# A change to a kernel

A Trainium2 kernel in Tile for eight cores. Each change is traced through the code before it is run; then its result is given, and at the end why.

## The inputs

From the reference program:

~~~python
kernel_name = 'mk_prb_d1_jaxref_r8_6e9a6e'
~~~

The reference program's inputs, by name, type and shape, before any split over the cores:

~~~text
L0_attn_x: bfloat16 [16, 256, 256]
L0_attn_wq: bfloat16 [256, 256]
L0_attn_wk: bfloat16 [256, 256]
L0_attn_wv: bfloat16 [256, 256]
L0_attn_wo: bfloat16 [256, 256]
L0_attn_fq1_w: bfloat16 [16, 16]
L0_attn_fq1_b: bfloat16 [16]
L0_attn_fq2_w: bfloat16 [16, 16]
L0_attn_fq2_b: bfloat16 [16]
L0_attn_fk1_w: bfloat16 [16, 16]
L0_attn_fk1_b: bfloat16 [16]
L0_attn_fk2_w: bfloat16 [16, 16]
L0_attn_fk2_b: bfloat16 [16]
L0_attn_norm_w: bfloat16 [16]
L0_ffn_router_w: bfloat16 [8, 256]
L0_ffn_gate_w: bfloat16 [8, 512, 256]
L0_ffn_up_w: bfloat16 [8, 512, 256]
L0_ffn_down_w: bfloat16 [8, 256, 512]
~~~

## The kernel

This version passes the check below.

~~~python
from contextlib import ExitStack
from concourse import mybir
BF = mybir.dt.bfloat16
F32 = mybir.dt.float32
ALU = mybir.AluOpType
ACTF = mybir.ActivationFunctionType
AX = mybir.AxisListType
ENG = mybir.EngineType
ALL = ("core_a", "core_b", "hbm")
GROUPS = [list(range(8))]
CAP = 128
def input_shard_spec():
    return {
        "L0_attn_x": (ALL, None, None),
        "L0_ffn_gate_w": (ALL, None, None),
        "L0_ffn_up_w": (ALL, None, None),
        "L0_ffn_down_w": (ALL, None, None),
    }
def kernel(tc, ins, outs):
    nc = tc.nc
    V, S, G, T = nc.vector, nc.scalar, nc.gpsimd, nc.tensor
    x, out = ins["L0_attn_x"], outs[0]
    with tc.sbuf_pool(name="cst", bufs=1) as cp, tc.sbuf_pool(name="rot", bufs=2) as rp, tc.psum_pool(
        name="ps", bufs=4
    ) as pp, ExitStack() as es:
        order = es.enter_context(ExitStack())
        order.enter_context(tc.manual_schedule(engines={ENG.PE, ENG.DVE, ENG.Activation, ENG.Pool, ENG.SP}))
        def mm(shape, dt=F32):
            return pp.tile(shape, dt, name="mm", tag="mm", bufs=7)
        def sb(name, shape, dt=BF):
            return cp.tile(shape, dt, name=name)
        gw = sb("gw", [128, 4, 256])
        uw = sb("uw", [128, 4, 256])
        dw = sb("dw", [128, 2, 512])
        xs = sb("xs", [128, 4, 256])
        wn = sb("wn", [128, 4, 2, 256])
        fw = sb("fw", [16, 4, 16])
        fb = sb("fb", [16, 5])
        rw = sb("rw", [8, 256])
        nc.sync.dma_start(
            out=xs[:].rearrange("p (b s) d -> p b s d", b=2), in_=x[:, :, :].rearrange("b (s p) d -> p b s d", p=128)
        )
        S.dma_start(out=uw[:], in_=ins["L0_ffn_up_w"][0].rearrange("(a p) h -> p a h", p=128))
        nc.sync.dma_start(out=gw[:], in_=ins["L0_ffn_gate_w"][0].rearrange("(a p) h -> p a h", p=128))
        nc.sync.dma_start(out=rw[:], in_=ins["L0_ffn_router_w"][:, :])
        for i, n in enumerate(["fq1", "fq2", "fk1", "fk2"]):
            nc.sync.dma_start(out=fw[:, i, :], in_=ins[f"L0_attn_{n}_w"][:, :])
        for i, n in ((2, "wv"), (1, "wk"), (0, "wq"), (3, "wo")):
            (nc.sync if i == 3 else S).dma_start(
                out=wn[:, i], in_=ins[f"L0_attn_{n}"][:, :].rearrange("(a p) d -> p a d", p=128)
            )
        ones = sb("ones", [128, 128])
        ident = sb("ident", [128, 128])
        rep = sb("rep", [16, 128])
        bd = sb("bd", [128, 128])
        bdq = sb("bdq", [128, 128])
        cmask = sb("cmask", [128, 64])
        upper = sb("upper", [128, 128])
        em4 = sb("em4", [128, 4], F32)
        emask = sb("emask", [128, 2], F32)
        lmask = sb("lmask", [128, 8, 8], F32)
        mhalf = sb("mhalf", [128, 32], F32)
        slot = sb("slot", [128, CAP])
        V.memset(ones[:], 1.0)
        V.memset(mhalf[:], -0.5)
        V.memset(em4[:], 1.0)
        V.memset(lmask[:], 1.0)
        def asel(o, i, pat, op, base, cm):
            G.affine_select(out=o, in_=i, pattern=pat, compare_op=op, fill=0.0, base=base, channel_multiplier=cm)
        asel(ident[:], ones[:], [[1, 128]], ALU.is_equal, 0, -1)
        G.dma_start(out=dw[:], in_=ins["L0_ffn_down_w"][0].rearrange("(a p) h -> p a h", p=128))
        for i, n in enumerate(["fq1_b", "fq2_b", "fk1_b", "fk2_b", "norm_w"]):
            G.dma_start(out=fb[:, i : i + 1], in_=ins[f"L0_attn_{n}"][:].unsqueeze(1))
        asel(rep[:], ones[0:16, :], [[0, 8], [1, 16]], ALU.is_equal, 0, -1)
        def late_constants():
            asel(bd[:], ones[:], [[-16, 8], [0, 16]], ALU.is_ge, 0, 1)
            asel(bd[:], bd[:], [[16, 8], [0, 16]], ALU.is_ge, 15, -1)
            asel(lmask[:], lmask[:], [[1, 8], [-1, 8]], ALU.is_gt, 0, 0)
            asel(upper[:], ones[:], [[1, 128]], ALU.is_gt, 0, -1)
            G.iota(slot[:], pattern=[[1, CAP]], base=1, channel_multiplier=0, allow_small_or_imprecise_dtypes=True)
            asel(em4[:], em4[:], [[-32, 4]], ALU.is_ge, 0, 1)
            asel(em4[:], em4[:], [[32, 4]], ALU.is_ge, 15, -1)
            for a in range(2):
                asel(cmask[a * 64 : a * 64 + 64, :], ones[a * 64 : a * 64 + 64, 0:64], [[1, 64]], ALU.is_ge, 0, -1)
        gum = sb("gum", [128, 4, 512])
        dm = sb("dm", [128, 4, 256])
        gua = sb("gua", [128, 8, 4, 512])
        da = sb("da", [128, 8, 4, 256])
        osb = sb("osb", [128, 4, 256])
        oall = [sb(f"oall{i}", [128, 8, 256]) for i in range(8)]
        most = sb("most", [16, 1], F32)
        mosts = sb("mosts", [16, 8, 1], F32)
        def busy(n):
            ps = mm([128, 128])
            for _ in range(n):
                T.matmul(ps[:], lhsT=ones[:], rhs=ones[:], start=True, stop=True)
        st = sb("st", [128, 4, 6], F32)
        mv = sb("mv", [128, 4, 2], F32)
        rs = sb("rs", [128, 4], F32)
        nm = sb("nm", [128, 4], F32)
        nr = sb("nr", [128, 4], F32)
        xn = sb("xn", [128, 4, 256])
        xT = sb("xT", [128, 2, 512])
        xnT = sb("xnT", [128, 2, 512])
        rwT = sb("rwT", [128, 2, 8])
        sw = sb("sw", [128, 8], F32)
        lg = sb("lg", [128, 4, 8], F32)
        pr = sb("pr", [128, 4, 8], F32)
        wk = sb("wk", [128, 4, 8], F32)
        wkb = sb("wkb", [128, 4, 8])
        keep = sb("keep", [128, 4, 8])
        slots = sb("slots", [128, 4, 8])
        mx = sb("mx", [128, 4], F32)
        sm = sb("sm", [128, 4], F32)
        gt = sb("gt", [128, 4, 8, 8], F32)
        eq = sb("eq", [128, 4, 8, 8], F32)
        def transposed(dst, src, eng):
            for k in range(2):
                ps = mm([128, 512], BF)
                for t in range(4):
                    T.transpose(ps[:, t * 128 : t * 128 + 128], src[:, t, k * 128 : k * 128 + 128], ident[:])
                eng[k](dst[:, k, :], ps[:])
        busy(22)
        for t in range(4):
            V.bn_stats(st[:, t, :], xs[:, t, :])
        for t in range(4):
            V.bn_aggr(mv[:, t, :], st[:, t, :])
        V.tensor_scalar_add(rs[:], mv[:, :, 1], 1e-5)
        G.tensor_tensor(out=rs[:], in0=rs[:], in1=mhalf[:, 0:4], op=ALU.pow)
        V.tensor_scalar_mul(nm[:], mv[:, :, 0], -1.0)
        transposed(xT, xs, (S.copy, V.tensor_copy))
        for w, src in enumerate((gw, uw)):
            for k in range(2):
                ps = mm([128, 512], BF)
                for a in range(4):
                    T.transpose(ps[:, a * 128 : a * 128 + 128], src[:, a, k * 128 : k * 128 + 128], ident[:])
                (V.tensor_copy if k else S.copy)(gum[:, w * 2 + k, :], ps[:])
        for c in range(2):
            ps = mm([128, 2, 256], BF)
            for a in range(2):
                for k in range(2):
                    T.transpose(
                        ps[:, a, k * 128 : k * 128 + 128],
                        dw[:, k, (2 * c + a) * 128 : (2 * c + a) * 128 + 128],
                        ident[:],
                    )
            (V.tensor_copy if c else S.copy)(dm[:, 2 * c : 2 * c + 2, :], ps[:])
        cc = es.enter_context(
            tc.collective(
                replica_groups=GROUPS, shared_outs=[gua[:], da[:], mosts[:]] + [o[:] for o in oall], sems=11
            )
        )
        def gather(dst, src, sem):
            i = cc.remote_dma_broadcast_einops(dst, src, remote_sem=sem, repeat="R p f -> S p R f")
            cc.wait_inc(sem, i, acquire=[dst])
        gather(gua[:].rearrange("p r a f -> p r (a f)"), gum[:].rearrange("p a f -> p (a f)"), cc.sems[0])
        gather(da[:].rearrange("p r a f -> p r (a f)"), dm[:].rearrange("p a f -> p (a f)"), cc.sems[1])
        ps = mm([128, 2, 8], BF)
        for k in range(2):
            T.transpose(ps[:, k, :], rw[:, k * 128 : k * 128 + 128], ident[0:8, 0:8])
        V.tensor_copy(rwT[:], ps[:])
        busy(6)
        psw = mm([128, 8])
        for k in range(2):
            T.matmul(psw[:], lhsT=ones[:], rhs=rwT[:, k], start=k == 0, stop=k == 1)
        psl = mm([128, 4, 8])
        for t in range(4):
            for k in range(2):
                T.matmul(psl[:, t], lhsT=xT[:, k, t * 128 : t * 128 + 128], rhs=rwT[:, k], start=k == 0, stop=k == 1)
        V.tensor_copy(sw[:], psw[:])
        def wide(a):
            return a.unsqueeze(2).broadcast_to([128, 4, 8])
        def center():
            for t in range(4):
                V.scalar_tensor_tensor(lg[:, t], sw[:], nm[:, t : t + 1], psl[:, t], op0=ALU.mult, op1=ALU.add)
        def choose(b):
            ts = slice(2 * b, 2 * b + 2)
            p, g, q = pr[:, ts], gt[:, ts], eq[:, ts]
            pj = p.unsqueeze(2).broadcast_to([128, 2, 8, 8])
            pe = p.unsqueeze(3).broadcast_to([128, 2, 8, 8])
            lm = lmask[:].unsqueeze(1).broadcast_to([128, 2, 8, 8])
            return [
                lambda: V.tensor_tensor(out=q, in0=pj, in1=pe, op=ALU.is_equal),
                lambda: V.tensor_tensor(out=g, in0=pj, in1=pe, op=ALU.is_gt),
                lambda: V.tensor_tensor(out=q, in0=q, in1=lm, op=ALU.mult),
                lambda: V.tensor_tensor(out=g, in0=g, in1=q, op=ALU.add),
                lambda: V.tensor_tensor(out=g, in0=g, in1=pj, op=ALU.mult),
                lambda: V.tensor_reduce(out=wk[:, ts], in_=g, axis=AX.X, op=ALU.add),
                lambda: V.tensor_single_scalar(keep[:, ts], wk[:, ts], 0.9, op=ALU.is_le),
                lambda: enlist(b),
                lambda: V.tensor_tensor(out=wkb[:, ts], in0=keep[:, ts], in1=p, op=ALU.mult),
            ]
        def enlist(b):
            ps = mm([128, 2, 8])
            for t in range(2):
                T.matmul(ps[:, t], lhsT=upper[:], rhs=keep[:, 2 * b + t], start=True, stop=t == 0)
            T.matmul(ps[:, 1], lhsT=ones[:], rhs=keep[:, 2 * b], start=False, stop=True)
            ts = slice(2 * b, 2 * b + 2)
            V.scalar_tensor_tensor(slots[:, ts], ps[:], 1.0, keep[:, ts], op0=ALU.add, op1=ALU.mult)
        chain = iter(
            [
                center,
                lambda: V.tensor_tensor(out=lg[:], in0=lg[:], in1=wide(rs[:]), op=ALU.mult),
                lambda: V.tensor_reduce(out=mx[:], in_=lg[:], axis=AX.X, op=ALU.max),
                lambda: V.tensor_tensor(out=lg[:], in0=lg[:], in1=wide(mx[:]), op=ALU.subtract),
                lambda: S.activation(pr[:], lg[:], ACTF.Exp),
                lambda: V.tensor_reduce(out=sm[:], in_=pr[:], axis=AX.X, op=ALU.add),
                lambda: V.reciprocal(sm[:], sm[:]),
                lambda: V.tensor_tensor(out=pr[:], in0=pr[:], in1=wide(sm[:]), op=ALU.mult),
                *choose(0),
                *choose(1),
            ]
        )
        def router(n):
            for _ in range(n):
                next(chain)()
        frep = sb("frep", [16, 4, 8, 16])
        fbd = sb("fbd", [128, 4, 128])
        bias = sb("bias", [128, 5], F32)
        wt = sb("wt", [128, 5, 2, 256])
        wot = sb("wot", [128, 2, 256])
        q = sb("q", [128, 2, 512])
        kk = sb("kk", [128, 2, 512])
        qeo = sb("qeo", [128, 2, 2, 512])
        kt = sb("kt", [128, 4, 256])
        def fold(i):
            wi, f = ((0, 0), (0, 1), (1, 2), (1, 3), (2, None))[i]
            ps = mm([128, 2, 256])
            for k in range(2):
                for g in range(2):
                    T.matmul(
                        ps[:, k, g * 128 : g * 128 + 128],
                        lhsT=wn[:, wi, g, k * 128 : k * 128 + 128],
                        rhs=ident[:] if f is None else fbd[:, f],
                        start=True,
                        stop=True,
                    )
            S.copy(wt[:, i], ps[:])
        def project(dst, b, g):
            pa, pb = mm([128, 512]), mm([128, 512])
            for pt, i in ((pa, b), (pb, b + 1)):
                for k in range(2):
                    T.matmul(
                        pt[:],
                        lhsT=wt[:, i, k, g * 128 : g * 128 + 128],
                        rhs=xnT[:, k, :],
                        start=k == 0,
                        stop=k == 1,
                    )
            t1 = rp.tile([128, 512], BF, name="t1")
            S.activation(t1[:], pa[:], ACTF.Identity, bias=bias[:, b : b + 1])
            V.scalar_tensor_tensor(dst[:, g], pb[:], bias[:, b + 1 : b + 2], t1[:], op0=ALU.add, op1=ALU.mult)
        def values(t):
            ps = mm([128, 16, 16])
            for k in range(2):
                T.matmul(ps[:], lhsT=xnT[:, k, t * 128 : t * 128 + 128], rhs=wt[:, 4, k], start=k == 0, stop=k == 1)
            S.copy(vb[0:64, t, :, 0, :], ps[0:64])
            S.copy(vb[64:128, t, :, 1, :], ps[64:128])
        over = sb("over", [1, 1], mybir.dt.int32)
        def longest():
            ps = mm([16, 2, 8])
            for t in range(4):
                T.matmul(ps[:, t // 2], lhsT=ones[:, 0:16], rhs=keep[:, t], start=t % 2 == 0, stop=t % 2 == 1)
            V.tensor_reduce(out=most[:], in_=ps[:], axis=AX.XY, op=ALU.max)
            gather(mosts[:], most[:], cc.sems[10])
        def overflow():
            V.tensor_reduce(out=over[:], in_=mosts[0:1], axis=AX.XY, op=ALU.max)
        hot = sb("hot", [128, 4, 8, CAP])
        spread = sb("spread", [CAP, 4, 8, 128])
        xe = sb("xe", [128, 2, 8, 2, CAP])
        ws = sb("ws", [CAP, 2, 8], F32)
        def mark(ids, t):
            V.tensor_tensor(
                out=hot[:, t],
                in0=ids[:].unsqueeze(1).broadcast_to([128, 8, CAP]),
                in1=slots[:, t].unsqueeze(2).broadcast_to([128, 8, CAP]),
                op=ALU.is_equal,
            )
        def route_x(b, e):
            ps = mm([128, 2, 2, CAP])
            for d in range(2):
                for k in range(2):
                    for t in range(2):
                        T.matmul(
                            ps[:, d, k],
                            lhsT=xn[:, 2 * b + t, k * 128 : k * 128 + 128],
                            rhs=hot[:, 2 * b + t, e + d],
                            start=t == 0,
                            stop=t == 1,
                        )
            (V.tensor_copy if e % 4 == 2 else S.copy)(xe[:, b, e : e + 2], ps[:])
        def route_w(b):
            ps = mm([CAP, 8])
            for e in range(8):
                for t in range(2):
                    T.matmul(
                        ps[:, e : e + 1],
                        lhsT=hot[:, 2 * b + t, e],
                        rhs=wkb[:, 2 * b + t, e : e + 1],
                        start=t == 0,
                        stop=t == 1,
                    )
            V.tensor_copy(ws[:, b], ps[:])
        def route_y(b):
            for t in range(2 * b, 2 * b + 2):
                ps = mm([CAP, 8, 128], BF)
                for e in range(8):
                    T.transpose(ps[:, e], hot[:, t, e], ident[:])
                (V.tensor_copy if t % 2 else S.copy)(spread[:, t], ps[:])
        oT = sb("oT", [128, 2, 512])
        kvs = sb("kvs", [128, 2, 2, 3, 128])
        sT = sb("sT", [128, 2, 4, 2, 2, 2, 64])
        def states(b):
            for g in range(2):
                ps = mm([128, 3, 8, 16])
                for j in range(3):
                    for i in range(j + 1):
                        t, a = 2 * b + i // 2, i % 2
                        T.matmul(
                            ps[:, j],
                            lhsT=kt[:, t, g * 128 : g * 128 + 128],
                            rhs=vb[:, t, g * 8 : g * 8 + 8, a, :],
                            start=i == 0,
                            stop=i == j,
                        )
                V.tensor_tensor(
                    out=kvs[:, b, g],
                    in0=ps[:].rearrange("p j h e -> p j (h e)"),
                    in1=bd[:].unsqueeze(1).broadcast_to([128, 3, 128]),
                    op=ALU.mult,
                )
        def scores(b, half):
            pss = {r: mm([128, 2, 2, 2, 64]) for r in (2 * half, 2 * half + 1)}
            for tt in range(2):
                for g in range(2):
                    for a in range(2):
                        c0 = (2 * b + tt) * 128 + a * 64
                        for r in pss:
                            T.matmul(
                                pss[r][a * 64 : a * 64 + 64, tt, g],
                                lhsT=kk[r * 32 : r * 32 + 32, g, c0 : c0 + 64],
                                rhs=qeo[r * 32 : r * 32 + 32, g, :, c0 : c0 + 64],
                                start=True,
                                stop=True,
                            )
            for r in pss:
                V.tensor_tensor(
                    out=sT[:, b, r].rearrange("p a b c f -> p (a b c) f"),
                    in0=pss[r][:].rearrange("p a b c f -> p (a b c) f"),
                    in1=cmask[:].unsqueeze(1).broadcast_to([128, 8, 64]),
                    op=ALU.mult,
                )
        def heads(b):
            po = mm([128, 2, 16, 16])
            for tt in range(2):
                rows = po[tt * 64 : tt * 64 + 64]
                t = 2 * b + tt
                first = True
                for a in range(2):
                    j = 2 * tt + a
                    if j == 0:
                        continue
                    for g in range(2):
                        c0 = t * 128 + a * 64
                        T.matmul(
                            rows[:, a, g * 8 : g * 8 + 8],
                            lhsT=q[:, g, c0 : c0 + 64],
                            rhs=kvs[:, b, g, j - 1],
                            start=first,
                            stop=False,
                            skip_group_check=True,
                        )
                        first = False
                for h in range(16):
                    p, par = h // 2, h % 2
                    T.matmul(
                        rows[:, :, h, :],
                        lhsT=sT[:, b, p % 4, tt, p // 4, par, :],
                        rhs=vb[:, t, h],
                        start=False,
                        stop=h == 15,
                        skip_group_check=True,
                    )
            sq = rp.tile([128, 32, 16], F32, name="sq")
            ob = rp.tile([128, 32, 16], F32, name="ob")
            ms = rp.tile([128, 32], F32, name="ms")
            on = rp.tile([128, 2, 256], BF, name="on")
            pv = po[:].rearrange("p a h e -> p (a h) e")
            S.activation(sq[:], pv, ACTF.Square, scale=0.25)
            S.copy(ob[:], pv)
            V.tensor_reduce(out=ms[:], in_=sq[:], axis=AX.X, op=ALU.add)
            V.tensor_scalar_add(ms[:], ms[:], 1e-5)
            G.tensor_tensor(out=ms[:], in0=ms[:], in1=mhalf[:], op=ALU.pow)
            G.tensor_tensor(
                out=on[:].rearrange("p a (h e) -> p (a h) e", e=16),
                in0=ob[:],
                in1=ms[:].unsqueeze(2).broadcast_to([128, 32, 16]),
                op=ALU.mult,
            )
            return on
        def turn(b, on):
            ps = mm([128, 2, 2, 128], BF)
            for k in range(2):
                for a in range(2):
                    T.transpose(ps[:, k, a], on[:, a, k * 128 : k * 128 + 128], ident[:])
            for k in range(2):
                dst = oT[:, k, b * 256 : b * 256 + 256].rearrange("p (t a c) -> p a t c", t=2, a=2)
                V.tensor_copy(dst, ps[:, k].rearrange("p a (t c) -> p a t c", t=2))
        def hidden(b, e):
            pg, pu = mm([128, 4, CAP]), mm([128, 4, CAP])
            for pt, o in ((pg, 0), (pu, 2)):
                for i in range(4):
                    for k in range(2):
                        T.matmul(
                            pt[:, i],
                            lhsT=gua[:, e, o + k, i * 128 : i * 128 + 128],
                            rhs=xe[:, b, e, k],
                            start=k == 0,
                            stop=k == 1,
                        )
            sg = rp.tile([128, 4, CAP], BF, name="sg")
            h = rp.tile([128, 4, CAP], BF, name="h", bufs=4)
            S.activation(sg[:], pg[:], ACTF.Silu)
            V.tensor_tensor(out=h[:], in0=pu[:], in1=sg[:], op=ALU.mult)
            return h
        def down(b, e, h):
            py = mm([CAP, 256])
            for i in range(4):
                T.matmul(py[:], lhsT=h[:, i], rhs=da[:, e, i], start=i == 0, stop=i == 3)
            y = rp.tile([CAP, 256], BF, name="y", bufs=5)
            S.activation(y[:], py[:], ACTF.Copy, scale=ws[:, b, e : e + 1])
            return y
        def scatter(b, e, y, acc):
            for t in range(2):
                T.matmul(
                    acc[:, t],
                    lhsT=spread[:, 2 * b + t, e],
                    rhs=y[:],
                    start=e == 0 and t == 0,
                    stop=e == 7,
                    skip_group_check=True,
                )
        def experts(b, after=()):
            acc = pp.tile([128, 2, 256], F32, name="acc", tag="acc", bufs=1)
            hs, ys = {}, {}
            back, lag = (2, 4) if after and b == 0 else (1, 2)
            for i in range(8 + lag):
                if i < 8:
                    hs[i] = hidden(b, i)
                if 0 <= i - back < 8:
                    ys[i - back] = down(b, i - back, hs[i - back])
                if 0 <= i - lag:
                    scatter(b, i - lag, ys[i - lag], acc)
                for at, fn in after:
                    if at == i:
                        fn(acc)
            return acc
        def silu_table():
            one = sb("one", [1, 1], F32)
            S.activation(one[:], ones[0:1, 0:1], ACTF.Silu)
        def center_x(t):
            if t == 2:
                S.activation(xn[:, t], xs[:, t], ACTF.Identity, bias=nr[:, t : t + 1], scale=rs[:, t : t + 1])
            else:
                (G if t == 3 else V).tensor_scalar(
                    xn[:, t], xs[:, t], nm[:, t : t + 1], rs[:, t : t + 1], op0=ALU.add, op1=ALU.mult
                )
        vb = sb("vb", [128, 4, 16, 2, 16])
        V.tensor_copy(frep[:], fw[:].unsqueeze(2).broadcast_to([16, 4, 8, 16]))
        router(1)
        fold(4)
        psf = mm([128, 4, 128])
        for i in range(4):
            T.matmul(psf[:, i], lhsT=frep[:, i].rearrange("p a b -> p (a b)"), rhs=rep[:], start=True, stop=True)
        busy(30)
        V.tensor_tensor(out=nr[:], in0=nm[:], in1=rs[:], op=ALU.mult)
        for t in (3, 2, 0):
            center_x(t)
        late_constants()
        G.memset(vb[:], 0.0)
        router(2)
        router(2)
        silu_table()
        center_x(1)
        V.tensor_tensor(
            out=fbd[:, 1:4], in0=psf[:, 1:4], in1=bd[:].unsqueeze(1).broadcast_to([128, 3, 128]), op=ALU.mult
        )
        router(1)
        V.tensor_scalar_mul(bdq[:], bd[:], 0.25)
        router(1)
        transposed(xnT, xn, (S.copy, V.tensor_copy))
        router(1)
        V.tensor_tensor(out=fbd[:, 0], in0=psf[:, 0], in1=bdq[:], op=ALU.mult)
        fold(2)
        fold(3)
        router(4)
        ps = mm([128, 5])
        T.matmul(ps[:], lhsT=rep[:], rhs=fb[:], start=True, stop=True)
        V.tensor_copy(bias[:], ps[:])
        router(1)
        V.tensor_scalar_mul(bias[:, 0:1], bias[:, 0:1], 0.25)
        router(2)
        project(kk, 2, 0)
        router(1)
        mark(slot, 0)
        router(1)
        mark(slot, 1)
        values(0)
        values(1)
        project(kk, 2, 1)
        values(2)
        values(3)
        fold(0)
        fold(1)
        V.tensor_reduce(out=emask[:, 0:1], in_=em4[:], axis=AX.X, op=ALU.add)
        V.tensor_scalar(emask[:, 1:2], emask[:, 0:1], -1.0, 1.0, op0=ALU.mult, op1=ALU.add)
        def queries(g):
            project(q, 0, g)
            for par in range(2):
                V.tensor_scalar_mul(qeo[:, g, par], q[:, g], emask[:, par : par + 1])
        def keys(t):
            ps = mm([128, 2, 256], BF)
            for d in range(2):
                for g in range(2):
                    c0 = (t + d) * 128
                    T.transpose(ps[:, d, g * 128 : g * 128 + 128], kk[:, g, c0 : c0 + 128], ident[:])
            (V.tensor_copy if t else S.copy)(kt[:, t : t + 2], ps[:])
        for e in range(0, 8, 2):
            route_x(0, e)
        route_w(0)
        def weights_o():
            ps = mm([128, 2, 256], BF)
            for k in range(2):
                for o in range(2):
                    T.transpose(ps[:, k, o * 128 : o * 128 + 128], wn[:, 3, o, k * 128 : k * 128 + 128], ident[:])
            S.activation(wot[:], ps[:], ACTF.Copy, scale=bias[:, 4:5])
        on = {}
        def attend(b):
            on[b] = heads(b)
        ov = out[:, :, :].rearrange("(r b) (s p) d -> p b r s d", r=8, p=128)
        def project_out(b, acc, first):
            for t in range(2):
                for k in range(2):
                    T.matmul(
                        acc[:, t],
                        lhsT=oT[:, k, (2 * b + t) * 128 : (2 * b + t) * 128 + 128],
                        rhs=wot[:, k],
                        start=first and k == 0 and t == 0,
                        stop=False,
                        skip_group_check=True,
                    )
                T.matmul(
                    acc[:, t], lhsT=ident[:], rhs=xs[:, 2 * b + t], start=False, stop=first, skip_group_check=True
                )
        part = sb("part", [128, 2, 256], F32)
        def finish_first():
            ps = mm([128, 2, 256])
            project_out(0, ps, True)
            V.tensor_tensor(out=osb[:, 0:2], in0=ps[:], in1=part[:], op=ALU.add)
            for t in range(2):
                send(t, t)
        def send(t, o):
            gather(oall[o][:], osb[:, t], cc.sems[2 + o])
            for r in range(2):
                nc.sync.dma_start(
                    out=ov[:, t // 2, 4 * r : 4 * r + 4, t % 2], in_=oall[o][:, 4 * r : 4 * r + 4]
                )
        acc = experts(
            0,
            (
                (0, lambda _: queries(0)),
                (0, lambda _: router(3)),
                (1, lambda _: queries(1)),
                (1, lambda _: keys(0)),
                (1, lambda _: router(4)),
                (2, lambda _: route_y(0)),
                (2, lambda _: router(2)),
                (2, lambda _: keys(2)),
                (3, lambda _: mark(slot, 2)),
                (3, lambda _: states(0)),
                (4, lambda _: mark(slot, 3)),
                (4, lambda _: scores(0, 0)),
                (5, lambda _: scores(0, 1)),
                (5, lambda _: route_x(1, 0)),
                (6, lambda _: attend(0)),
                (6, lambda _: states(1)),
                (7, lambda _: scores(1, 0)),
                (7, lambda _: route_x(1, 2)),
                (8, lambda _: scores(1, 1)),
                (8, lambda _: route_w(1)),
                (9, lambda _: attend(1)),
                (9, lambda _: route_x(1, 4)),
            ),
        )
        S.copy(part[:], acc[:])
        acc = experts(
            1,
            (
                (0, lambda _: route_x(1, 6)),
                (0, lambda _: weights_o()),
                (1, lambda _: route_y(1)),
                (2, lambda _: turn(0, on[0])),
                (2, lambda _: longest()),
                (3, lambda _: finish_first()),
                (4, lambda _: turn(1, on[1])),
                (5, lambda acc: project_out(1, acc, False)),
                (6, lambda _: overflow()),
            ),
        )
        V.tensor_copy(osb[:, 2], acc[:, 0])
        S.copy(osb[:, 3], acc[:, 1])
        for t in range(2, 4):
            send(t, t)
        rv = nc.values_load(over[:], min_val=0, max_val=256, skip_runtime_bounds_check_because="a list counts 256 tokens")
        order.close()
        with tc.If(rv > CAP):
            for n in range(1, 2):
                rest = sb(f"rest{n}", [128, CAP])
                V.tensor_scalar_add(rest[:], slot[:], float(n * CAP))
                for b in range(2):
                    for t in range(2):
                        mark(rest, 2 * b + t)
                    for e in range(0, 8, 2):
                        route_x(b, e)
                    route_w(b)
                    route_y(b)
                    acc = experts(b)
                    V.tensor_tensor(
                        out=osb[:, 2 * b : 2 * b + 2], in0=acc[:], in1=osb[:, 2 * b : 2 * b + 2], op=ALU.add
                    )
            for t in range(4):
                send(t, 4 + t)
~~~

## The check

Each version is built for the chip and then run in the instruction-level simulator with its race detector on. The run must end, and the outputs must be finite and agree with the reference within bounds. A version can fail by a data race, a semaphore race, a deadlock, NaN or inf, wrong values, a read of memory that it has not written, or a refusal by the build. The simulator fills memory that was never written with NaN and refuses most reads of bytes that still belong to an earlier tile. Tile gives a tile its slot at its first write; tiles of one tag take their slots in the order in which the code first writes them, while other ready work may be reordered; a deadlock over slots is found when the kernel is built. The race detector takes semaphore waits and drains, with what follows from them, as order. Queue order serves between TensorE's matmuls and transposes, except in the row-tile case below; on another engine it does not order a compute instruction's write after an earlier compute instruction's read, whatever the distance. It also counts as data races, when nothing orders them, two engines on one PSUM bank and 32-partition quadrant, reads included; two matmuls from different row tiles of one tiling mode into one bank and quadrant; and two Pool instructions in which different Q7 cores both read or both write the same 16 partitions, the cores being counted from each operand's start partition. A wait on an engine's compute instruction covers its earlier compute instructions. Most reads of SBUF or PSUM bytes last written under another tensor's name are refused, padding included.

## Change 1, to the kernel above

~~~diff
--- before.py
+++ after.py
@@ -61,6 +61,7 @@
         lmask = sb("lmask", [128, 8, 8], F32)
         mhalf = sb("mhalf", [128, 32], F32)
         slot = sb("slot", [128, CAP])
+        pslot = sb("pslot", [CAP, 1], F32)
         V.memset(ones[:], 1.0)
         V.memset(mhalf[:], -0.5)
         V.memset(em4[:], 1.0)
@@ -78,6 +79,7 @@
             asel(lmask[:], lmask[:], [[1, 8], [-1, 8]], ALU.is_gt, 0, 0)
             asel(upper[:], ones[:], [[1, 128]], ALU.is_gt, 0, -1)
             G.iota(slot[:], pattern=[[1, CAP]], base=1, channel_multiplier=0, allow_small_or_imprecise_dtypes=True)
+            G.iota(pslot[:], pattern=[[0, 1]], base=1, channel_multiplier=1, allow_small_or_imprecise_dtypes=True)
             asel(em4[:], em4[:], [[-32, 4]], ALU.is_ge, 0, 1)
             asel(em4[:], em4[:], [[32, 4]], ALU.is_ge, 15, -1)
             for a in range(2):
@@ -190,6 +192,16 @@
                 lambda: enlist(b),
                 lambda: V.tensor_tensor(out=wkb[:, ts], in0=keep[:, ts], in1=p, op=ALU.mult),
             ]
+        slotT = sb("slotT", [16, 2, 128])
+        rows = [nc.dram_tensor(f"slot_rows{b}", [16, 128], BF) for b in range(2)]
+        every = sb("every", [CAP, 2, 16, 128])
+        def tell(b):
+            ps = mm([16, 128], BF)
+            T.transpose(ps[:], slots[:, 2 * b : 2 * b + 2].rearrange("p t e -> p (t e)"), ident[:])
+            V.tensor_copy(slotT[:, b], ps[:])
+            row = rows[b]
+            nc.sync.dma_start(out=row[:, :], in_=slotT[:, b])
+            nc.sync.dma_start(out=every[:, b], in_=row[:, :].unsqueeze(0).broadcast_to([CAP, 16, 128]))
         def enlist(b):
             ps = mm([128, 2, 8])
             for t in range(2):
@@ -301,12 +313,15 @@
                         stop=t == 1,
                     )
             V.tensor_copy(ws[:, b], ps[:])
-        def route_y(b):
-            for t in range(2 * b, 2 * b + 2):
-                ps = mm([CAP, 8, 128], BF)
-                for e in range(8):
-                    T.transpose(ps[:, e], hot[:, t, e], ident[:])
-                (V.tensor_copy if t % 2 else S.copy)(spread[:, t], ps[:])
+        def route_y(b, shift=0.0):
+            V.tensor_scalar(
+                spread[:, 2 * b : 2 * b + 2].rearrange("p t e c -> p (t e) c"),
+                every[:, b],
+                pslot[:],
+                shift,
+                op0=ALU.subtract,
+                op1=ALU.is_equal,
+            )
         oT = sb("oT", [128, 2, 512])
         kvs = sb("kvs", [128, 2, 2, 3, 128])
         sT = sb("sT", [128, 2, 4, 2, 2, 2, 64])
@@ -503,6 +518,7 @@
         project(kk, 2, 0)
         router(1)
         mark(slot, 0)
+        tell(0)
         router(1)
         mark(slot, 1)
         values(0)
@@ -573,11 +589,12 @@
                 (1, lambda _: queries(1)),
                 (1, lambda _: keys(0)),
                 (1, lambda _: router(4)),
-                (2, lambda _: route_y(0)),
                 (2, lambda _: router(2)),
+                (2, lambda _: tell(1)),
                 (2, lambda _: keys(2)),
                 (3, lambda _: mark(slot, 2)),
                 (3, lambda _: states(0)),
+                (3, lambda _: route_y(0)),
                 (4, lambda _: mark(slot, 3)),
                 (4, lambda _: scores(0, 0)),
                 (5, lambda _: scores(0, 1)),
@@ -623,7 +640,7 @@
                     for e in range(0, 8, 2):
                         route_x(b, e)
                     route_w(b)
-                    route_y(b)
+                    route_y(b, float(n * CAP))
                     acc = experts(b)
                     V.tensor_tensor(
                         out=osb[:, 2 * b : 2 * b + 2], in0=acc[:], in1=osb[:, 2 * b : 2 * b + 2], op=ALU.add
~~~

### Trace

1. The hunks, in order.
 - Constant `pslot` [128,1] F32, in pool `cp` with one buffer.
 - A Pool `iota` in `late_constants` that fills `pslot`.
 - `slotT` [16,2,128] BF, two DRAM tensors `slot_rows0/1` [16,128], `every` [128,2,16,128] BF, and `tell(b)`: one PE transpose into an `mm` tile, one DVE copy, two SP DMAs.
 - `route_y` loses two 8-transpose groups with their `mm` tiles and copies, and becomes one DVE `tensor_scalar` into `spread`.
 - `tell(0)` is added after `mark(slot, 0)`.
 - `tell(1)` is added at trip 2 of `experts(0)`, and `route_y(0)` moves from trip 2 to trip 3.
 - The overflow branch passes `float(n * CAP)`.

2. `pslot`. `pattern=[[0, 1]], base=1, channel_multiplier=1` gives p+1 on partition p: 1, 64, 128 on partitions 0, 63, 127. F32 holds these exactly. All 128 partitions are written from start partition 0, so each Q7 core writes its own 16. The neighbouring Pool instructions touch `slot` and `em4`, which are other bytes. The first reader is `route_y(0)` on DVE, a tile access that carries a semaphore.

3. Is `slots` complete when `tell` reads it? `chain` has 8 entries, then 9 for each `choose`. The router counts 1, 2, 2, 1, 1, 1, 4, 1, 2 consume entries 0 to 14. The `router(1)` after `project(kk, 2, 0)` runs entry 15, `enlist(0)`, which writes `slots[:, 0:2]`. Then come `mark(slot, 0)` and `tell(0)`. The next `router(1)` is entry 16. In `experts`, `router(3)` runs 17 to 19, `router(4)` runs 20 to 23, and `router(2)` runs 24, `enlist(1)`, and 25. `tell(1)` follows that `router(2)` in the tuple, and same-trip entries run in tuple order. Both halves are written before they are read.

4. The transpose. Input `slots[:, 2b:2b+2]` viewed as [128,16] is contiguous per partition; the output is [16,128] BF, 256 bytes in one bank. Input and output dtypes match, 128 columns is an even count, and the step is one, so every pair is an aligned word. Positions reach 256 at most, and bf16 holds every integer to 256, so nothing rounds. The DVE copy reads 16 partitions and writes `slotT[:, b]`, also partitions 0 to 15.

5. PSUM slots. `mm` has 7 buffers and `acc` one, eight banks. The tile in `tell` is written by one PE instruction and read at once by one DVE copy after it in program order. With order fixed by `manual_schedule`, its slot waits only on tiles whose readers stand earlier in the code. The old `route_y` tiles and the waits on them go together, and nothing else held those tiles. No cycle forms on PE, DVE or ACT. On SP, the first added DMA waits on the DVE copy, the second on the first DMA; earlier SP work is loads, which need neither.

6. Does anything order the DRAM read after the DRAM write? `nc.sync.dma_start(out=row[:, :], in_=slotT[:, b])` is followed on the same queue by a DMA that reads `row`. The Trainium skill's page on DMA says two DMAs on one queue are not ordered and that the completion semaphore must be waited on. The code writes no wait; Tile must add it from its access record. The buffer is made with `nc.dram_tensor` and not by a DRAM pool. Tile generates dependencies per instruction from RAW, WAR and WAW histories, and both accesses name the same tensor over the same 16×128 region. A printed hint supports DRAM tracking: `send(t, 4 + t)` rewrites the `ov` bytes that the earlier `send` wrote, with no written wait there either, though that branch need not be taken. No printed line shows a DRAM tensor being left out. The order rests on Tile's tracking; this is the residual risk.

7. DMA shapes. The write is [16,128] on both sides. The read is a [128,16,128] source with step 0 on the leading dim; a repeated source is allowed, and the destination `every[:, b]` names each element once. Even at one descriptor per 256-byte row that is 2048 per side over 16 engines, 128 each, far below 65,535. There is no cast, so HWDGE is legal. Separate `rows[b]` tensors leave no reuse hazard between `tell(0)` and `tell(1)`.

8. Values of the new `route_y`. `every[p, b, t*8+e, c]` is the slot of token c in tile 2b+t for expert e. The operation is (slot − (p+1)) == shift. The old value was `hot[c, t, e, p]`, which is slot == p+1. They agree at shift 0: slot 5 hits p=4; slot 0 gives −(p+1), never 0; slot 130 gives 129−p, at least 2, so no hit. In the branch `rest` is p+1+128 and shift is 128, so slot 130 hits p=1. The `spread` view merges t (step 1024) and e (step 128, count 8) cleanly. One F32 pointer scalar plus one immediate is legal on DVE; both SBUF inputs start at partition 0.

9. Timing of `spread`. In `experts(0)` the lag is 4, so the first `scatter` is in trip 4; `route_y(0)` closes trip 3. In `experts(1)` the lag is 2, and `route_y(1)` closes trip 1. In the branch, `route_y` stands before `experts(b)`, and its write after the earlier matmul reads is ordered through tile tracking. `every` persists in `cp`, so both halves are still valid there.

10. Space. The main terms: 15,328 bytes up to `slot`; 90,112 for `gum` to `osb` and eight `oall`; the remaining constants bring `cp` to about 177,504, and `rp` adds 21,248: 198,752 before the change. Added are 32 + 512 + 8,192 = 8,736, making 207,488. The limit is about 212,800, leaving about 5,300 bytes, so it fits.

11. Weighing. Arithmetic, trip order, slots, operands and space all close. The riskiest new access is the read of `row`; it closes by the dependency Tile draws between the two DMAs on one tensor. If that tracking skipped raw DRAM tensors, a data race would come first. The forecast is a pass, with the race as the alternative.

Verdict before the run: it passes the check (chance of passing: 70 in 100).

### Result

The version passed the check.

## Why change 1 passed

A near version produced NaN or inf:

~~~text
concourse.bass_interp.WorkerFailure: Worker process crashed during simulation: 1 (exit code 1), 2 (exit code 1), 3 (exit code 1), 4 (exit code 1), 5 (exit code 1), 7 (exit code 1)
Worker 1 raised bass_rust.NonfiniteError: mm_437 has 2048 nan elements, 100%
(The other workers' errors are in this exception's `raised`, and on stderr.)
~~~

From that version to this one:

~~~diff
--- before.py
+++ after.py
@@ -517,7 +517,7 @@
         router(2)
         project(kk, 2, 0)
-        tell(0)
         router(1)
         mark(slot, 0)
+        tell(0)
         router(1)
         mark(slot, 1)
~~~

The tightest place is where `tell(0)` stands. It transposes `slots[:, 0:2]`, and the only writer of those bytes is the `scalar_tensor_tensor` in `enlist(0)`. That is entry 15 of `chain`: 8 leading entries, then the eighth of `choose(0)`. The router calls before `project(kk, 2, 0)` consume 15 entries, 0 to 14. The `router(1)` right after it therefore runs `enlist(0)`, and `mark(slot, 0)` and `tell(0)` follow.

The near version calls `tell(0)` between `project(kk, 2, 0)` and that `router(1)`. Tile takes dependencies in code order, so no earlier write exists for the read to wait on. The simulator fills unwritten memory with NaN, and the transpose passes it on. The message fits: `mm_437` has 2048 NaN elements, 100%, and 16 × 128 = 2048 is the whole tile `mm([16, 128], BF)` in `tell`. The message does not name the source, but the two versions differ only in the place of `tell(0)`. Its transpose reads `slots` and `ident`, and earlier transposes already use `ident`, so the NaN comes from `slots`.

The deciding rule comes from the code and the stated check: the write must precede the read in the code. `tell(1)` keeps it too, after the `router(2)` that runs entry 24, `enlist(1)`. The row read back from DRAM also ran clean under the race detector, though the code writes no wait there.

On a chip. No chip run of this version is shown, and a pass in the simulator leaves that open.

The trace in hindsight. The forecast was right. Step 3 decided it: recounted, the listed router calls sum to 15, `enlist(0)` is entry 15 and `enlist(1)` entry 24, each ahead of its `tell`. Step 10 recounts to 177,504 + 21,248 + 8,736 = 207,488, leaving about 5,300 of about 212,800 bytes. Step 6 rested on a guess: no printed line shows that Tile tracks a tensor made with `nc.dram_tensor`. The pass settles it for this checker: no race and right values between the two DMAs on `row`. The overflow branch's values, argued in step 8, are confirmed only if the inputs took that branch, which is not shown.

To carry over. When a new consumer is placed among calls that step an iterator of closures, count the entries consumed before it and check that the closure writing its input has already run.
